# A change to a kernel

A Trainium2 kernel in raw Bass. Each change is traced through the code before it is run; then its result is given, and at the end why.

## The inputs

The reference program's inputs, by name, type and shape:

~~~text
x: float32 [64, 128, 256]
ctx_1024: float32 [64, 128, 256]
L0_xattn_igate_w: float32 [4, 768]
L0_xattn_igate_b: float32 [4]
L0_xattn_fgate_w: float32 [4, 768]
L0_xattn_fgate_b: float32 [4]
L0_xattn_out_w: float32 [256]
L0_ffn_weight: float32 [256, 256]
L1_xattn_Wq: float32 [256, 256]
L1_xattn_Wkv: float32 [256, 512]
L1_ffn_w_gate: float32 [1024, 256]
L1_ffn_w_up: float32 [1024, 256]
L1_ffn_w_down: float32 [256, 1024]
~~~

## The kernel

This version passes the check below. Parts that the changes do not touch are left out, as marked.

~~~python
from contextlib import ExitStack
import concourse.bass as bass
from concourse import mybir
P = 128
B = 64
E = 256
NH = 4
DH = E // NH
EC = E // P
GB = 4
NG = B // GB
INNER = 1024
IC = INNER // P
AUG = DH + 1
VG = E + 2 * NH + NH
BANKS = 8
SUM_BANK = (5, 0, 1, 5)
LN_EPS = 1e-5
# ... lines 19 to 26 stand in the diff
F32 = mybir.dt.float32
F16 = mybir.dt.float16
BF16 = mybir.dt.bfloat16
STAGES = ("GA", "T1", "F0", "DX", "MB", "QK", "T2", "SC", "UA", "WT", "UB", "O", "TQ", "VG", "TT")
# ... lines 31 to 37 left out
def half(b):
    return ("UA" if b < GB // 2 else "UB"), b % (GB // 2)
class Banks:
# ... lines 41 to 43 left out
        for i, use in enumerate(order):
            k = (start + i) % BANKS
            count[k] += 1
            self.at[use] = (k, count[k] + before)
# ... lines 48 to 54 stand in the diff
        def sem(name):
            return ctx.enter_context(nc.semaphore(name))
# ... lines 57 to 64 stand in the diff
        minus_half = sb("minus_half", [P, 16])
        pick = sb("pick", [96, 16, P], BF16)
        unpick = sb("unpick", [96, 16, P], BF16)
        below = sb("below", [P, 2])
        magic = sb("magic", [P, 1])
        zero = sb("zero", [P, 4])
        WX = sb("WX", [P, EC, VG])
        WGQ = sb("WGQ", [P, EC, 2 * NH])
# ... lines 73 to 88 stand in the diff
        orow = sb("orow", [1, E])
        xg = sb("xg", [P, 2, GB, E])
        cg = sb("cg", [P, 2, GB, E])
        qn = sb("qn", [P, GB, E])
        qcT = [sb(f"qcT{p}", [P, 2 * EC, GB, P]) for p in range(2)]
        keyT = [sb(f"keyT{p}", [P, EC, GB * P]) for p in range(2)]
# ... lines 95 to 112 left out
        C = sb("C", [P, GB, NH, P])
# ... lines 114 to 126 left out
        x1T = sb("x1T", [P, GB, E])
# ... lines 128 to 138 left out
        def flat(t):
            names = " ".join("abc"[:len(t.shape) - 1])
            return t[tuple(slice(None) for _ in t.shape)].rearrange(f"p {names} -> p ({names})")
        def rows(t, n, dt=F32):
            return flat(t).bitcast(dt).rearrange("p (r n) -> p r n", n=n) if dt != F32 else \
# ... lines 144 to 150 stand in the diff
        wload = [sem(f"wload{i}") for i in range(8)]
        consts = sem("consts")
        sel0 = sem("sel0")
        wprep = sem("wprep")
# ... lines 155 to 157 left out
        wcopy = sem("wcopy")
# ... lines 159 to 198 left out
        FB = 4
        fx = [xg[:, 0, :, :], xg[:, 1, :, :], cg[:, 0, :, :], cg[:, 1, :, :]]
        fn = raw[:, 0:GB, :]
        fr = raw[:, GB:2 * GB, :]
        famax = sb("famax", [P, FB])
        fainv = sb("fainv", [P, FB])
        fscale = sb("fscale", [P, FB])
# ... lines 206 to 221 stand in the diff
        hback = sb("hback", [P, FB])
        fy = nrm[:, 0:2, :]
        fo = [x1, x2]
        f_in = [sem(f"f_in{p}") for p in range(4)]
        f_out = [sem(f"f_out{p}") for p in range(2)]
        f_n = sem("f_n")
# ... lines 228 to 233 stand in the diff
        f_hstep = sem("f_hstep")
# ... lines 235 to 257 stand in the diff
        def schedule(eng, turn):
            turn(Banks(FIRST, 0, 0), 0, None, None, None, None, 0)
            turn(Banks(SECOND, len(FIRST), 0), 1, 0, None, None, None, 1)
            start = len(FIRST) + len(SECOND)
            turn(Banks(BODY, start, 0), 2, 1, 0, None, None, 0)
            turn(Banks(BODY, start, ROUNDS), 3, 2, 1, 0, None, 1)
            with eng.Fori(0, NG // 2 - 2) as j:
                for p in range(2):
                    z = 2 * j + p + 2
                    turn(Banks(BODY, start, z * ROUNDS), z + 2, z + 1, z, z - 1, z - 2, p)
            turn(Banks(NEXT, start, (NG - 2) * ROUNDS), None, NG - 1, NG - 2, NG - 3, NG - 4, 0)
            turn(Banks(LAST, start + len(NEXT), (NG - 2) * ROUNDS), None, None, NG - 1, NG - 2, NG - 3, 1)
        def closing(turn):
            turn(Banks([], 0, 0), None, None, None, NG - 1, NG - 2, 0)
        def feed_forward(eng, turn, first_phase=None):
            turn(0, 0, True, False)
            if first_phase is not None:
                closing(first_phase)
            with eng.Fori(0, NG // 4 - 1) as j:
                for p in range(4):
                    turn(4 * j + p + 1, (p + 1) % 4, False, False)
            for g in range(NG - 3, NG):
                turn(g, g % 4, False, g == NG - 1)
        @block.sync
        def _(sp):
            sp.dma_start(grow[0:NH, :], ig_w).then_inc(wload[0], 16)
            sp.dma_start(grow[NH:2 * NH, :], fg_w).then_inc(wload[0], 16)
            sp.dma_start(brow[:, 0:NH], ig_b.rearrange("(o n) -> o n", o=1)).then_inc(wload[0], 16)
            sp.dma_start(brow[:, NH:], fg_b.rearrange("(o n) -> o n", o=1)).then_inc(wload[0], 16)
            sp.dma_start(orow[:, :], out_w.rearrange("(o n) -> o n", o=1)).then_inc(wload[0], 16)
            sp.dma_start(WX[:, :, 0:E], wkv[:, E:].rearrange("(c p) n -> p c n", p=P)).then_inc(wload[0], 16)
            sp.dma_start(w_qk[:, 0:2, :], wq.rearrange("(c p) n -> p c n", p=P)).then_inc(wload[1], 16)
            sp.dma_start(w_qk[:, 2:4, :], wkv[:, 0:E].rearrange("(c p) n -> p c n", p=P)).then_inc(wload[1], 16)
            sp.dma_start(w_raw[0], w0.rearrange("(c p) n -> p c n", p=P)).then_inc(wload[2], 16)
            sp.dma_start(w_raw[1], w_gate.rearrange("(c p) n -> p c n", p=P)).then_inc(wload[3], 16)
            sp.dma_start(w_raw[2], w_up.rearrange("(c p) n -> p c n", p=P)).then_inc(wload[4], 16)
            sp.dma_start(xg[:, 0, :, :], grp(x, 0)).then_inc(x_in[0], 16)
            sp.dma_start(w_raw[3], w_down.rearrange("(c p) n -> p c n", p=P)).then_inc(wload[5], 16)
            sp.dma_start(cg[:, 0, :, :], grp(ctx_in, 0)).then_inc(c_in[0], 16)
            def store(g):
                sp.wait_ge(x3_ready, GB * g + GB)
                sp.dma_start(grp(out, g), x3[:, :, :]).then_inc(x_out, 16)
            def load(g, p):
                sp.wait_ge(vaug_ready, GB * (g - 1))
                sp.dma_start(cg[:, p, :, :], grp(ctx_in, g)).then_inc(c_in[p], 16)
            def load_x(g, p):
                sp.wait_ge(x1_ready, g - 1)
                sp.dma_start(xg[:, p, :, :], grp(x, g)).then_inc(x_in[p], 16)
            sp.dma_start(xg[:, 1, :, :], grp(x, 1)).then_inc(x_in[1], 16)
            sp.dma_start(cg[:, 1, :, :], grp(ctx_in, 1)).then_inc(c_in[1], 16)
            load(2, 0)
            load_x(2, 0)
            with sp.Fori(0, NG // 2 - 2) as j:
# ... lines 311 to 315 left out
            load(NG - 1, 1)
            store(NG - 4)
            load_x(NG - 1, 1)
            store(NG - 3)
            store(NG - 2)
            sp.wait_ge(x1_ready, NG)
# ... lines 322 to 342 stand in the diff
        def _(pe):
            pe.wait_ge(consts, 1)
            pe.wait_ge(wprep, 1)
            for c in range(EC):
                pe.transpose(ps[0][:, 8 * c:8 * c + 8], grow[:, c * P:(c + 1) * P], ident[0:8, 0:8])
                mm = pe.transpose(ps[0][:, 16 + 8 * c:24 + 8 * c], gsum[:, c * P:(c + 1) * P], ident[0:8, 0:8])
            mm.then_inc(wpe, 1)
            pe.matmul(ps[1][:, 0:8], ones[0:1, :], brow[:, :], start=True, stop=True)
            pe.matmul(ps[1][:, 128:128 + E], ones[0:1, :], orow[:, :], start=True, stop=True).then_inc(wpe, 1)
            pe.wait_ge(wload[1], 32)
            for w in range(2):
                for r in range(EC):
                    for c in range(EC):
                        mm = pe.transpose(ps[2 + w][:, c * E + r * P:c * E + (r + 1) * P],
                                          w_qk[:, 2 * w + r, c * P:(c + 1) * P], ident[:, :])
                mm.then_inc(wpe, 1)
            def total(n):
                pe.wait_ge(wprep, 2 + n)
                pe.matmul(ps[SUM_BANK[n]][:, 0:1], ones[:, :], part_abs[:, n:n + 1],
                          start=True, stop=True).then_inc(sums, 1)
            total(0)
            pe.wait_ge(wcopy, 4)
            for f in range(EC):
                for c in range(EC):
# ... lines 367 to 373 stand in the diff
                    total(n + 1)
                pe.wait_ge(tern, n + 1)
                for c in range(cols):
                    if done >= 2:
                        pe.wait_ge(wcopy, 5 + done - 1)
                    for r in range(rows_n):
                        src = (w_tern[n][:, r, c * P:(c + 1) * P] if n < 3 else
                               w_tern[n][:, 4 * r + c // 2, (c % 2) * P:(c % 2 + 1) * P])
                        mm = pe.transpose(pb[c % 2][:, r * P:(r + 1) * P], src, ident_h[:, :])
                    mm.then_inc(turned, 1)
                    done += 1
            pe.wait_ge(ready, 3)
            def turn(bank, n, m, z, y, w, p):
                q = 1 - p
                def open_(stage, i=0):
                    k, value = bank(stage, i)
                    pe.wait_ge(clear[k], value)
                    return ps[k]
                def shut(mm, stage, i=0):
                    mm.then_inc(full[bank(stage, i)[0]], 1)
# ... lines 394 to 396 left out
                for stage in STAGES:
                    if (stage, 0) not in bank.at:
                        continue
                    if stage == "QK":
                        pe.wait_ge(key_ready, m + 1)
                        for pair in range(GB // 2):
                            o = [open_("QK", 2 * pair + odd) for odd in range(2)]
                            for i in range(GB):
                                b, c = 2 * pair + i // 2, i % 2
                                mm = [pe.matmul(o[odd][:, i * P:(i + 1) * P],
                                                qcT[q][odd * DH:(odd + 1) * DH, EC + c, b, :],
                                                qcT[q][odd * DH:(odd + 1) * DH, c, b, :],
# ... lines 409 to 411 left out
                    if stage == "DX":
                        pe.wait_ge(spl_ready, m + 1)
                        for b in range(GB):
# ... lines 415 to 417 left out
                            for h in range(NH):
                                mm = pe.matmul(o[:, h * P:(h + 1) * P], unpick[:, 4 * b + h, :],
# ... lines 420 to 422 left out
                    if stage == "TQ":
                        for b in range(GB):
# ... lines 425 to 430 left out
                            for c in range(EC):
                                mm = pe.transpose(o[:, (2 + c) * P:(3 + c) * P],
                                                  cg[:, p, b, c * P:(c + 1) * P], ident[:, :])
                            shut(mm, "TQ", b)
                    if stage == "TT":
                        for r in range(EC):
                            o = open_("TT", r)
                            for c in range(EC):
                                mm = pe.matmul(o[:, :], GT[:, c, r * P:(r + 1) * P],
# ... lines 440 to 442 left out
                    if stage == "VG":
                        for b in range(GB):
# ... lines 445 to 449 left out
                            for c in range(EC):
                                mm = pe.matmul(o[:, E:E + 2 * NH], qcT[p][:, c, b, :], WGQ[:, c, :],
# ... lines 452 to 465 left out
                    if stage in ("UA", "UB"):
                        for b in range(GB):
# ... lines 468 to 475 left out
                            for h in range(NH):
                                mm = pe.matmul(o[:, h * AUG:(h + 1) * AUG], C[:, b, h, :],
                                               vaug[q][:, b, h, :], start=True, stop=True)
                            shut(mm, *half(b))
                    if stage in ("T1", "T2"):
                        for b in range(GB):
                            o = open_(stage, b)
                            pe.wait_ge(nrm_ready[stage == "T2"], GB * z + b + 1)
                            for c in range(EC):
                                mm = pe.transpose(o[:, c * P:(c + 1) * P], nrm[:, b, c * P:(c + 1) * P], ident[:, :])
                            shut(mm, stage, b)
                    if stage == "F0":
                        for b in range(GB):
                            o = open_("F0", b)
                            moved("T1", b)
                            for c in range(EC):
                                mm = pe.matmul(o[:, 0:E], x1T[:, b, c * P:(c + 1) * P], W0T[:, c, :],
                                               start=(c == 0), stop=(c == EC - 1))
                            shut(mm, "F0", b)
                    if stage == "SC":
                        for b in range(GB):
                            o = open_("SC", b)
                            moved("T2", b)
                            for c in range(EC):
                                mm = pe.matmul(o[:, 0:P], x2T[:, b, c * P:(c + 1) * P],
                                               keyT[p][:, c, b * P:(b + 1) * P],
                                               start=(c == 0), stop=(c == EC - 1))
                            shut(mm, "SC", b)
# ... lines 504 to 508 left out
                    if stage == "O":
                        for b in range(GB):
                            o = open_("O", b)
                            moved("WT", b)
                            shut(pe.matmul(o[:, 0:E], ewT[:, b, :], vg[p][:, b, 0:E],
# ... lines 514 to 571 stand in the diff
            act.wait_ge(wpe, 1)
            for c in range(EC):
                act.activation(WGQ[:, c, :], ps[0][:, 8 * c:8 * c + 8], ACT.Copy, scale=8.0)
                a = act.activation(WX[:, c, E:E + 8], ps[0][:, 16 + 8 * c:24 + 8 * c], ACT.Copy)
            a.then_inc(wcopy, 1)
            act.wait_ge(wpe, 2)
            act.activation(gate_bias[:, :], ps[1][:, 0:8], ACT.Copy)
            act.activation(head_scale[:, :], ps[1][:, 128:128 + E], ACT.Copy, bias=1.0).then_inc(wcopy, 1)
            for w in range(2):
                act.wait_ge(wpe, 3 + w)
                act.activation(w_qkT[:, 2 * w:2 * w + 2, :], ps[2 + w][:, :].rearrange("p (c n) -> p c n", c=2),
                               ACT.Copy).then_inc(wcopy, 1)
# ... lines 584 to 590 stand in the diff
                    done += 1
                    act.wait_ge(turned, done)
                    dst = (W0T[:, c, :] if n == 0 else WGU[:, c, n - 1, :] if n < 3 else WD[:, c, :])
                    act.activation(dst, pb[c % 2][:, 0:(E if n in (0, 3) else INNER)], ACT.Copy).then_inc(wcopy, 1)
            act.wait_ge(wcopy, 19)
            act.sem_inc(ready, 1)
            def turn(bank, n, m, z, y, w, p):
                q = 1 - p
                def filled(stage, i=0):
                    k, value = bank(stage, i)
                    act.wait_ge(full[k], value)
                    return ps[k], clear[k]
# ... lines 603 to 609 stand in the diff
                    act.wait_ge(shift_ready[1], y + 1)
                    if not isinstance(y, int) or y > 0:
                        act.wait_ge(f_r, GB * y)
                    for b in range(GB):
# ... lines 614 to 621 stand in the diff
                    if stage == "F0" and y is not None:
                        normalise_rows()
                    if stage == "T2" and w is not None:
                        store_rows()
                    if stage == "GA":
                        o, done = filled("GA")
                        act.activation(ncs[:, :], o[0:96, P:2 * P], ACT.Copy)
                        act.activation(am[:, 0, :], o[0:96, 0:P], ACT.Copy).then_inc(done, 1)
                    if stage in ("T1", "T2"):
                        for b in range(GB):
                            o, done = filled(stage, b)
                            act.activation((x1T if stage == "T1" else x2T)[:, b, :], o[:, 0:E], ACT.Copy).then_inc(done, 1)
# ... lines 634 to 641 left out
                    if stage == "SC":
                        for b in range(GB):
                            o, done = filled("SC", b)
                            act.wait_ge(maxed, GB * z + b + 1)
                            act.activation(ew[:, b, :], o[:, 0:P], ACT.Exp, bias=negmax[:, b:b + 1],
                                           accum_out=esum[:, b:b + 1]).then_inc(done, 1)
                    if stage == "TQ":
                        act.wait_ge(shift_ready[0], n + 1)
                        for b in range(GB):
                            act.activation(qn[:, b, :], xg[:, p, b, :], ACT.Identity, scale=rs[0][:, b:b + 1],
                                           bias=shift[0][:, b:b + 1]).then_inc(qn_ready, 1)
                        for b in range(GB):
                            o, done = filled("TQ", b)
                            act.activation(qcT[p][:, :, b, :], o[:, :].rearrange("p (c s) -> p c s", c=4),
                                           ACT.Copy).then_inc(done, 1)
                    if stage in ("UA", "UB"):
                        for b in range(GB):
                            if half(b)[0] != stage:
                                continue
                            o, done = filled(*half(b))
                            v = o[:, 0:NH * AUG].rearrange("p (h d) -> p h d", h=NH)
                            act.activation(us[:, b, :, :], v, ACT.Copy)
                            act.activation(usq[:, b, :, :], v[:, :, 0:DH], ACT.Square).then_inc(done, 1)
                    if stage == "WT":
                        for b in range(GB):
                            o, done = filled("WT", b)
                            act.activation(ewT[:, b, :], o[:, 0:P], ACT.Copy).then_inc(done, 1)
                    if stage == "TT":
                        for r in range(EC):
                            o, done = filled("TT", r)
                            act.activation(keyT[p][:, r, :], o[:, :], ACT.Copy).then_inc(done, 1)
                        k, value = bank("TT", EC - 1)
                        act.wait_ge(clear[k], value + 1)
                        act.sem_inc(key_ready, 1)
                    if stage == "VG":
                        for b in range(GB):
                            o, done = filled("VG", b)
                            act.activation(vg[p][:, b, :], o[:, 0:VG], ACT.Copy).then_inc(done, 1)
                            if y is not None:
                                scale_row(b)
                        act.wait_ge(gstep, 4 * n + 3)
                        act.activation(gexp[:, :, :], gabs[:, :, :], ACT.Exp, scale=-1.0).then_inc(g_exp, 1)
                        act.wait_ge(g_exp, n + 1)
                        act.activation(glog[:, :, :], gexp[:, :, :], ACT.Ln, bias=1.0).then_inc(g_log, 1)
                if w is not None and z is None:
                    normalise_rows()
                    store_rows()
                if y is not None and n is None:
                    for b in range(GB):
                        scale_row(b)
# ... lines 692 to 733 stand in the diff
            pool.memset(below[:, :], -1.0)
            pool.memset(ident_h[:, :], 0.0)
# ... lines 736 to 743 stand in the diff
            pool.memset(unpick[:, :, :], 0.0)
            pool.memset(nlf[:, :, :], 0.0)
            pool.memset(igr[:, :, :], 0.0)
            for p in range(2):
                pool.memset(vaug[p][:, :, :, DH:AUG], 1.0)
            for c in range(EC):
                last = pool.memset(WX[:, c, E + 2 * NH:VG], 0.0)
            last.then_inc(sel0, 1)
# ... lines 752 to 755 left out
            for c in range(EC):
                for k in range(2):
                    last = pool.memset(WX[k * DH:(k + 1) * DH, c, E + 2 * NH + 2 * c + k:E + 2 * NH + 2 * c + k + 1],
                                       1.0 / DH)
            last.then_inc(sel0, 1)
            pool.wait_ge(sel0, 3)
            n = 3
            for m in (ident, ident_h):
# ... lines 764 to 776 left out
            pool.sem_inc(ready, 1)
# ... lines 778 to 780 left out
            def shifts(k, i, group):
# ... lines 782 to 784 left out
                pool.tensor_tensor(shift[k][:, :], zero[:, 0:GB], shift[k][:, :],
                                   ALU.subtract).then_inc(shift_ready[k], 1)
            def cut(bank, pair):
                for b in (2 * pair, 2 * pair + 1):
                    k, value = bank("DX", b)
                    hold("pool", pool, clear[k], value + 1)
                    pool.affine_select(out=D[:, b, :, :], in_=D[:, b, :, :], compare_op=ALU.is_ge, fill=0.0,
                                       base=0, pattern=[[0, NH], [1, P]], channel_multiplier=-1).then_inc(d_cut, 1)
            def turn(bank, n, m, z, y, w, p):
                if m is not None:
                    cut(bank, 0)
                if z is not None:
                    power(2, z)
                if m is not None:
                    cut(bank, 1)
                def scale_heads(b):
                    k, value = bank(*half(b))
# ... lines 802 to 805 left out
                if m is not None:
                    scale_heads(0)
                    scale_heads(1)
                if n is not None:
                    power(0, n)
                    shifts(0, 0, n)
                if m is not None:
# ... lines 813 to 816 left out
                if z is not None:
                    power(3, z)
                    shifts(1, 3, z)
                if m is not None:
                    power(1, m)
                if n is not None:
                    for b in range(GB):
                        k, value = bank("VG", b)
                        pool.wait_ge(clear[k], value + 1)
# ... lines 826 to 862 stand in the diff
            dve.wait_ge(wload[0], 96)
            dve.tensor_tensor(gsum[:, :], grow[:, E:2 * E], grow[:, 2 * E:3 * E], ALU.add).then_inc(wprep, 1)
            chain = [0]
# ... lines 866 to 869 left out
            def statistics(i, src, group):
                for b in range(GB):
                    dve.bn_stats(st[i][:, b, :], src[:, b, :]).then_inc(stats[i], 1)
                hold("dve", dve, stats[i], GB * group + GB)
# ... lines 874 to 876 left out
                dve.tensor_scalar(ve[i][:, :], mv[i][:, :, 1], LN_EPS, 64.0 if i == 0 else 1.0,
                                  ALU.add, ALU.mult).then_inc(veps[i], 1)
            def part_sum(n):
                dve.wait_ge(wload[2 + n], 16)
                dve.tensor_reduce(part_abs[:, n:n + 1], w_raw[n], AX.XY, ALU.add,
                                  apply_absolute_value=True).then_inc(wprep, 1)
            part_sum(0)
            for n, count in enumerate((E * E, INNER * E, INNER * E, INNER * E)):
# ... lines 885 to 890 left out
                link(dve.tensor_scalar(mean_abs[:, n:n + 1], ps[SUM_BANK[n]][:, 0:1], 1.0 / count, Q_EPS,
                                       ALU.mult, ALU.max))
                link(dve.reciprocal(mean_inv[:, n:n + 1], mean_abs[:, n:n + 1]))
                link(dve.tensor_scalar(w_raw[n], w_raw[n], mean_inv[:, n:n + 1], ROUND, ALU.mult, ALU.add))
                link(dve.tensor_scalar(w_raw[n], w_raw[n], ROUND, 1.0, ALU.subtract, ALU.min))
                if n == 3:
                    dve.wait_ge(turned, 2)
# ... lines 898 to 905 stand in the diff
            dve.sem_inc(ready, 1)
            def normalise(i, dst, src, group, done):
                dve.wait_ge(rstd[i], group + 1)
                for b in range(GB):
                    dve.tensor_scalar(dst[:, b, :], src[:, b, :], mv[i][:, b, 0:1], rs[i][:, b:b + 1],
                                      ALU.subtract, ALU.mult).then_inc(done, 1)
            def turn(bank, n, m, z, y, w, p):
                q = 1 - p
                def filled(stage, i=0):
                    k, value = bank(stage, i)
                    dve.wait_ge(full[k], value)
                    return ps[k], clear[k]
# ... lines 918 to 927 left out
                if m is not None:
# ... lines 929 to 934 left out
                    dve.scalar_tensor_tensor(out=r1[:, :, :], in0=hi_b[:, :, :], scalar=below[0:96, 0:1],
                                             in1=am[:, :, :], op0=ALU.mult, op1=ALU.add).then_inc(sstep, 1)
# ... lines 937 to 939 left out
                    dve.scalar_tensor_tensor(out=spl[q][:, :, :], in0=mid_b[:, :, :], scalar=below[0:96, 1:2],
                                             in1=r1[:, :, :], op0=ALU.mult, op1=ALU.add).then_inc(spl_ready, 1)
                    dve.tensor_tensor(mT[:, :], ncs[0:16, :], am[0:16, 1, :], ALU.subtract).then_inc(m_ready, 1)
                if z is not None:
                    for b in range(GB):
                        o, done = filled("F0", b)
                        dve.scalar_tensor_tensor(out=x2[:, b, :], in0=o[:, 0:E], scalar=mean_abs[:, 0:1],
                                                 in1=x1[:, b, :], op0=ALU.mult, op1=ALU.add).then_inc(done, 1)
# ... lines 948 to 955 left out
                if y is not None:
                    dve.wait_ge(f_am, y + 1)
                    dve.tensor_scalar(fscale[:, :], famax[:, :], Q_EPS, None, ALU.max).then_inc(f_sc, 1)
                if m is not None:
                    cut_product(0)
                if y is not None:
                    dve.wait_ge(f_sc, 3 * y + 1)
                    dve.reciprocal(fainv[:, :], fscale[:, :]).then_inc(f_sc, 1)
# ... lines 964 to 970 left out
                if z is not None:
# ... lines 972 to 977 left out
                    dve.reciprocal(einv[:, :], esum[:, :]).then_inc(inved, 1)
# ... lines 979 to 981 left out
                if m is not None:
                    for b in range(GB):
                        moved(*half(b))
                        dve.tensor_reduce(hvar[:, 4 * b:4 * b + 4], usq[:, b, :, :], AX.X, ALU.add).then_inc(u_copied, 1)
# ... lines 986 to 991 left out
                    dve.tensor_scalar(hn[:, :], he[:, :], NORM_EPS, 1e18, ALU.add, ALU.min).then_inc(hchain, 1)
# ... lines 993 to 997 left out
                    dve.tensor_tensor(hsum[:, :], hvar[:, :], he[:, :], ALU.add).then_inc(hchain, 1)
                    dve.wait_ge(hchain, 5 * m + 5)
                    dve.tensor_scalar(hv[:, :], hsum[:, :], 1.0 / DH, None, ALU.mult).then_inc(h_var, 1)
                if z is not None:
# ... lines 1002 to 1004 left out
                    for b in range(GB):
                        o, done = filled("O", b)
                        dve.scalar_tensor_tensor(out=x3[:, b, :], in0=o[:, 0:E], scalar=einv[:, b:b + 1],
                                                 in1=x2[:, b, :], op0=ALU.mult, op1=ALU.add).then_inc(done, 1)
                    moved("O", GB - 1)
                    dve.sem_inc(x3_ready, GB)
                    statistics(3, x3, z)
                if m is not None:
# ... lines 1013 to 1018 left out
                    dve.tensor_tensor(x1[:, :, :], xg[:, q, :, :], hh[:, :, :], ALU.add).then_inc(x1_ready, 1)
# ... lines 1020 to 1022 left out
                if n is not None:
                    moved("VG", GB - 1)
                    dve.tensor_tensor(gates[:, :, :], vg[p][:, :, E:E + 2 * NH],
                                      gate_bias[:, :].unsqueeze(1).broadcast_to([P, GB, 2 * NH]),
                                      ALU.add).then_inc(gstep, 1)
# ... lines 1028 to 1031 left out
                    dve.tensor_copy(igr[:, :, 0:16].rearrange("p k (b h) -> p k b h", b=GB),
                                    gates[:, :, 0:NH].unsqueeze(1).broadcast_to(rep)).then_inc(g_ready, 1)
                    dve.tensor_scalar(gneg[:, :, :], gneg[:, :, :], 0.0, None, ALU.max).then_inc(gstep, 1)
                if n is not None:
                    dve.wait_ge(gstep, 4 * n + 4)
                    dve.wait_ge(g_log, n + 1)
                    dve.tensor_tensor(nlf[:, :, 0:16].rearrange("p k (b h) -> p k b h", b=GB),
                                      gneg[:, :, :].unsqueeze(1).broadcast_to(rep),
                                      glog[:, :, :].unsqueeze(1).broadcast_to(rep), ALU.add).then_inc(g_ready, 1)
                if m is not None:
                    normalise(1, nrm, x1, m, nrm_ready[0])
            schedule(dve, turn)
            dve.sem_inc(phase1, 1)
            def scales(g, p):
                dve.wait_ge(fsc1, 2 * g + 2)
                dve.tensor_copy(fback[:, p, :, :], back[:, bass.ds(g * FB, FB), :]).then_inc(f_back, 1)
            def ffn_mul(i, s, g, p):
                if s == 0:
                    dve.wait_ge(f_back, g + 1)
                dve.wait_ge(u_full, i + 1)
# ... lines 1052 to 1074 stand in the diff
                    i = FB * g + s
                    ffn_mul(i, s, g, p % 2)
                    row_scale(i, s)
                    if s == 1 and not last:
                        scales(g + 1, 1 - p % 2)
            feed_forward(dve, ffn_turn, turn)
# ... lines 1081 to 1084 left out
def kernel(**inputs):
# ... lines 1086 to 1091 left out
    for name in _INS:
        a = _np.ascontiguousarray(inputs[name])
        arrays[f"in_{name}_dram"] = a
        args.append(nc.dram_tensor(f"in_{name}_dram", a.shape, _mybir.dt.from_np(a.dtype), kind="ExternalInput").ap())
    for i, (shape, dtype) in enumerate(_OUTS):
        dt = _mybir.dt.from_np(_np.dtype(dtype))
        args.append(nc.dram_tensor(f"out_{i}_dram", shape, dt, kind="ExternalOutput").ap())
# ... lines 1099 to 1101 left out
~~~

## The check

Each version is built for the chip and then run in the instruction-level simulator with its race detector on. The run must end, and the outputs must be finite and agree with the reference within bounds. A version can fail by a data race, a semaphore race, a deadlock, NaN or inf, wrong values, a read of memory that it has not written, or a refusal by the build. The simulator fills memory that was never written with NaN and refuses most reads of bytes that still belong to an earlier tile.

## Change 1, to the kernel above

~~~diff
--- before.py
+++ after.py
@@ -19,8 +19,6 @@
 NORM_EPS = 1e-8
 Q_EPS = 1e-5
 ROUND = 12582912.0
-OFFSET = 1536.0
-CODE = 8388608.0 + 0x6600
 ALU = mybir.AluOpType
 ACT = mybir.ActivationFunctionType
 AX = mybir.AxisListType
@@ -48,7 +46,7 @@
     def __call__(self, stage, i=0):
         return self.at[(stage, i)]
 def build(nc, x, ctx_in, ig_w, ig_b, fg_w, fg_b, out_w, w0, wq, wkv, w_gate, w_up, w_down, out):
-    rows_q = nc.dram_tensor("rows_q", [B, P, E], F32, kind="Internal").ap()
+    rows_q = nc.dram_tensor("rows_q", [B, P, E], BF16, kind="Internal").ap()
     with ExitStack() as ctx:
         def sb(name, shape, dt=F32):
             return ctx.enter_context(nc.sbuf_tensor(name, shape, dt))
@@ -57,8 +55,7 @@
         banks = ctx.enter_context(nc.psum_tensor("bank", [P, BANKS, 512], F32))
         ps = [banks[:, k, :] for k in range(BANKS)]
         ident = sb("ident", [P, P])
-        ident_h = sb("ident_h", [P, P], F16)
-        offset_h = sb("offset_h", [P, P], F16)
+        ident_h = sb("ident_h", [P, P], BF16)
         upto = sb("upto", [P, P])
         before = sb("before", [P, P])
         ones = sb("ones", [P, P])
@@ -73,16 +70,15 @@
         gate_bias = sb("gate_bias", [P, 2 * NH])
         GT = sb("GT", [P, EC, E])
         W0T = sb("W0T", [P, EC, E])
-        WGU = sb("WGU", [P, EC, 2, INNER], F16)
-        WD = sb("WD", [P, IC, E], F16)
-        WDsum = sb("WDsum", [P, E], F16)
+        WGU = sb("WGU", [P, EC, 2, INNER], BF16)
+        WD = sb("WD", [P, IC, E], BF16)
         head_scale = sb("head_scale", [P, E])
         mean_abs = sb("mean_abs", [P, 4])
         mean_inv = sb("mean_inv", [P, 4])
         part_abs = sb("part_abs", [P, 4])
         raw = sb("raw", [P, 8, E])
         wtmp = sb("wtmp", [P, 8, E])
-        wtern = sb("wtern", [P, 8, E], F16)
+        wtern = sb("wtern", [P, 8, E], BF16)
         grow = sb("grow", [2 * NH, 3 * E])
         gsum = sb("gsum", [2 * NH, E])
         brow = sb("brow", [1, 2 * NH])
@@ -144,7 +140,7 @@
                 flat(t).rearrange("p (r n) -> p r n", n=n)
         w_qk, w_qkT = x1T, hh
         w_raw = [x2T[:, 0:2, :], raw[:, :, :], rows(D, E), rows(C, E)]
-        halves = rows(wtmp, E, F16)
+        halves = rows(wtmp, E, BF16)
         w_tern = [wtern[:, 0:2, :], halves[:, 0:8, :], halves[:, 8:16, :], wtern[:, :, :]]
         full = [sem(f"full{k}") for k in range(BANKS)]
         clear = [sem(f"clear{k}") for k in range(BANKS)]
@@ -206,16 +202,13 @@
         fs127 = sb("fs127", [P, FB])
         back = sb("back", [P, B, 2])
         fback = sb("fback", [P, 2, FB, 2])
-        fq = [flat(qcT[k // 2]).rearrange("p (i n) -> p i n", i=2)[:, k % 2, :].rearrange("p (s e) -> p s e", s=FB)
-              for k in range(4)]
-        fq_low = [t.bitcast(F16).rearrange("p s (e w) -> p s e w", w=2)[:, :, :, 0] for t in fq]
-        fqT = sb("fqT", [P, 2, EC, P], F16)
+        fq = sb("fq", [P, FB, E], BF16)
+        fqT = sb("fqT", [P, FB, EC, P], BF16)
         fsil = flat(D).rearrange("p (i n) -> p i n", i=2)
         fh = flat(C).rearrange("p (i n) -> p i n", i=2)
         fhr = flat(wtmp).rearrange("p (i n) -> p i n", i=2)
-        fhr_low = fhr.bitcast(F16).rearrange("p i (n w) -> p i n w", w=2)[:, :, :, 0]
-        fhT = sb("fhT", [P, 2, INNER], F16)
-        fhT_words = fhT[:, :, :].bitcast(F32)
+        fhq = sb("fhq", [P, 2, INNER], BF16)
+        fhT = sb("fhT", [P, FB, IC, P], BF16)
         hmax = sb("hmax", [P, FB])
         hstep7 = sb("hstep7", [P, FB])
         hscale = sb("hscale", [P, FB])
@@ -228,6 +221,7 @@
         f_am = sem("f_am")
         f_sc = sem("f_sc")
         f_r = sem("f_r")
+        f_q = sem("f_q")
         q_out = sem("q_out")
         f_back = sem("f_back")
         f_hm = sem("f_hm")
@@ -235,23 +229,22 @@
         f_hs = sem("f_hs")
         f_hback = sem("f_hback")
         f_hr = sem("f_hr")
+        f_hq = sem("f_hq")
         f_y = sem("f_y")
         f_done = sem("f_done")
         fsc1 = sem("fsc1")
-        wdsum = sem("wdsum")
-        t_full, t_clear = sem("t_full"), sem("t_clear")
+        x_turned = [sem(f"x_turned{s}") for s in range(FB)]
+        h_turned = [sem(f"h_turned{s}") for s in range(FB)]
         g_full, g_clear = sem("g_full"), sem("g_clear")
         u_full, u_clear = sem("u_full"), sem("u_clear")
-        h_full, h_clear = sem("h_full"), sem("h_clear")
         o_full, o_clear = sem("o_full"), sem("o_clear")
         phase1 = sem("phase1")
-        held = {"dve": sem("held_dve"), "pool": sem("held_pool")}
+        held = {"dve": sem("held_dve"), "pool": sem("held_pool"), "sp": sem("held_sp")}
         def hold(name, eng, semaphore, value):
             eng.wait_ge(semaphore, value)
             eng.sem_inc(held[name], 1)
-        bG, bU, bT, bH, bO = 0, 2, 4, 5, 6
+        bG, bU, bO = 0, 2, 4
         gate, up = (banks[:, k:k + 2, :].rearrange("p k n -> p (k n)") for k in (bG, bU))
-        bank_t, bank_h = ps[bT].bitcast(F16), ps[bH].bitcast(F16)
         block = ctx.enter_context(nc.Block())
         def grp(t, g):
             return t[bass.ds(g * GB, GB), :, :].rearrange("b s e -> s b e")
@@ -322,21 +315,39 @@
             sp.wait_ge(vaug_ready, GB * NG)
             sp.wait_ge(x_out, 16 * (NG - 1))
             sp.wait_ge(q_out, 16 * (NG - 2) + 16)
+            def rows_turned(b, s):
+                sp.dma_start_transpose(fqT[:, s, :, :], rows_q[b, :, :] if isinstance(b, int) else
+                                       rows_q[bass.ds(b, 1), :, :].rearrange("o s e -> (o s) e")).then_inc(x_turned[s], 16)
+            def product_turned(i, s):
+                hold("sp", sp, f_hq, i + 1)
+                sp.dma_start_transpose(fhT[:, s, :, :], fhq[:, s % 2, :]).then_inc(h_turned[s], 16)
+            for b in range(FB):
+                rows_turned(b, b)
             for g in range(4):
-                sp.dma_start(fq[g], grp(rows_q, g)).then_inc(f_in[g], 16)
                 sp.dma_start(fx[g], grp(out, g)).then_inc(f_in[g], 16)
             store(NG - 1)
-            sp.wait_ge(f_r, GB * NG)
-            sp.dma_start(grp(rows_q, NG - 1), fr).then_inc(q_out, 16)
+            sp.wait_ge(f_q, NG + 1)
+            sp.dma_start(grp(rows_q, NG - 1), fq[:, :, :]).then_inc(q_out, 16)
             sp.wait_ge(q_out, 16 * NG + 16)
             def turn(g, p, first, last):
-                if not first and not (isinstance(g, int) and g + 3 >= NG):
-                    q = (p + 3) % 4
-                    sp.dma_start(fq[q], grp(rows_q, g + 3)).then_inc(f_in[q], 16)
-                    sp.dma_start(fx[q], grp(out, g + 3)).then_inc(f_in[q], 16)
-                sp.wait_ge(f_done, FB * g + FB)
-                sp.dma_start(grp(out, g), fo[p % 2][:, :, :]).then_inc(f_out[p % 2], 16)
+                for s in range(FB):
+                    i = FB * g + s
+                    if not last:
+                        hold("sp", sp, u_full, i + 1)
+                        rows_turned(i + FB, s)
+                    if s > 1 or not first:
+                        product_turned(i - 2, (s + 2) % FB)
+                    if s == FB - 1 and not first:
+                        sp.wait_ge(f_done, FB * g + 2)
+                        sp.dma_start(grp(out, g - 1), fo[(p + 1) % 2][:, :, :]).then_inc(f_out[(p + 1) % 2], 16)
+                        if not (isinstance(g, int) and g + 3 >= NG):
+                            q = (p + 3) % 4
+                            sp.dma_start(fx[q], grp(out, g + 3)).then_inc(f_in[q], 16)
             feed_forward(sp, turn)
+            product_turned(B - 2, 2)
+            product_turned(B - 1, 3)
+            sp.wait_ge(f_done, B + 2)
+            sp.dma_start(grp(out, NG - 1), fo[1][:, :, :]).then_inc(f_out[1], 16)
             for p in range(2):
                 sp.wait_ge(f_out[p], 8 * NG + 16)
         @block.tensor
@@ -367,7 +378,7 @@
                     mm = pe.matmul(ps[4][:, f * E:(f + 1) * E], w_qkT[:, 2 + c, f * P:(f + 1) * P],
                                    w_qkT[:, c, :], start=(c == 0), stop=(c == EC - 1))
             mm.then_inc(wpe, 1)
-            pb = [ps[6][:, :].bitcast(F16), ps[7][:, :].bitcast(F16)]
+            pb = [ps[6][:, :].bitcast(BF16), ps[7][:, :].bitcast(BF16)]
             done = 0
             for n, (rows_n, cols) in enumerate(((2, 2), (8, 2), (8, 2), (2, 8))):
                 if n < 3:
@@ -514,58 +525,32 @@
                                            start=True, stop=True), "O", b)
             schedule(pe, turn)
             pe.wait_ge(phase1, 2)
-            def quant_t(i, s, g, p):
-                if s == 0:
-                    pe.wait_ge(f_in[p], 8 * (g - p) + 32)
-                pe.wait_ge(t_clear, i + 1)
-                for c in range(EC):
-                    mm = pe.transpose(bank_t[:, c * P:(c + 1) * P], fq_low[p][:, s, c * P:(c + 1) * P], ident_h[:, :])
-                mm.then_inc(t_full, 1)
-            def gate_up(i, s):
-                pe.wait_ge(t_clear, i + 2)
+            def gate_up(i, s, g):
+                pe.wait_ge(x_turned[s], 16 * g + 16)
                 for which, (k, clear_k, full_k) in enumerate(((bG, g_clear, g_full), (bU, u_clear, u_full))):
                     pe.wait_ge(clear_k, i + 1)
                     for half in range(2):
                         for c in range(EC):
-                            mm = pe.matmul(ps[k + half], fqT[:, s % 2, c, :],
+                            mm = pe.matmul(ps[k + half], fqT[:, s, c, :],
                                            WGU[:, c, which, half * 512:(half + 1) * 512],
                                            start=(c == 0), stop=(c == EC - 1))
                     mm.then_inc(full_k, 1)
-            def product_rows(i, s):
-                pe.wait_ge(f_hr, i + 1)
-                pe.wait_ge(h_clear, i + 1)
+            def down(i, s, g):
+                pe.wait_ge(o_clear, i + 5)
+                pe.wait_ge(h_turned[s], 16 * g + 16)
                 for c in range(IC):
-                    mm = pe.transpose(bank_h[:, c * P:(c + 1) * P], fhr_low[:, s % 2, c * P:(c + 1) * P], ident_h[:, :])
-                mm.then_inc(h_full, 1)
-            def down(i, s):
-                pe.wait_ge(o_clear, i + 1)
-                o = ps[bO + s % 2]
-                pe.matmul(o[:, 0:E], offset_h[:, :], WDsum[:, :], start=True, stop=False)
-                pe.wait_ge(h_clear, i + 2)
-                for c in range(IC):
-                    mm = pe.matmul(o[:, 0:E], fhT[:, s % 2, c * P:(c + 1) * P], WD[:, c, :],
-                                   start=False, stop=(c == IC - 1))
+                    mm = pe.matmul(ps[bO + s][:, 0:E], fhT[:, s, c, :], WD[:, c, :],
+                                   start=(c == 0), stop=(c == IC - 1))
                 mm.then_inc(o_full, 1)
-            quant_t(0, 0, 0, 0)
-            pe.wait_ge(wdsum, 2)
             def ffn_turn(g, p, first, last):
                 for s in range(FB):
                     i = FB * g + s
-                    gate_up(i, s)
-                    if s < FB - 1:
-                        quant_t(i + 1, s + 1, g, p)
-                    elif not last:
-                        quant_t(i + 1, 0, g + 1, (p + 1) % 4)
-                    if s > 1 or not first:
-                        product_rows(i - 2, s + 2)
-                    if s > 2 or not first:
-                        down(i - 3, s + 1)
+                    gate_up(i, s, g)
+                    if not first:
+                        down(i - 4, s, g - 1)
             feed_forward(pe, ffn_turn)
-            product_rows(B - 2, 2)
-            down(B - 3, 1)
-            product_rows(B - 1, 3)
-            down(B - 2, 2)
-            down(B - 1, 3)
+            for s in range(FB):
+                down(B - FB + s, s, NG - 1)
         @block.scalar
         def _(act):
             act.preload_act_table_set("natural_log_exp_and_others")
@@ -584,7 +569,7 @@
             act.wait_ge(wpe, 5)
             act.activation(GT[:, :, :], ps[4][:, :].rearrange("p (c n) -> p c n", c=2), ACT.Copy,
                            scale=1.0 / 16.0).then_inc(wcopy, 1)
-            pb = [ps[6][:, :].bitcast(F16), ps[7][:, :].bitcast(F16)]
+            pb = [ps[6][:, :].bitcast(BF16), ps[7][:, :].bitcast(BF16)]
             done = 0
             for n, cols in enumerate((2, 2, 2, 8)):
                 for c in range(cols):
@@ -603,7 +588,7 @@
                 def scale_row(b):
                     if b == 0:
                         act.wait_ge(f_sc, 3 * y + 3)
-                        act.wait_ge(q_out, 16 * y + 16)
+                        act.wait_ge(f_q, y + 1)
                     act.activation(fr[:, b, :], fn[:, b, :], ACT.Identity, scale=fs127[:, b:b + 1],
                                    bias=magic[:, 0:1]).then_inc(f_r, 1)
                 def normalise_rows():
@@ -614,8 +599,8 @@
                         act.activation(fn[:, b, :], x3[:, b, :], ACT.Identity, scale=rs[3][:, b:b + 1],
                                        bias=shift[1][:, b:b + 1]).then_inc(f_n, 1)
                 def store_rows():
-                    act.wait_ge(f_r, GB * w + GB)
-                    act.dma_start(grp(rows_q, w), fr).then_inc(q_out, 16)
+                    act.wait_ge(f_q, w + 2)
+                    act.dma_start(grp(rows_q, w), fq[:, :, :]).then_inc(q_out, 16)
                 for stage in STAGES:
                     if (stage, 0) not in bank.at:
                         continue
@@ -692,42 +677,39 @@
             schedule(act, turn)
             act.sem_inc(phase1, 1)
             act.wait_ge(phase1, 2)
-            def quantised_t(i, s):
-                act.wait_ge(t_full, i + 1)
-                act.activation(fqT[:, s % 2, :, :], bank_t[:, 0:E].rearrange("p (c t) -> p c t", c=EC),
-                               ACT.Copy, bias=-OFFSET).then_inc(t_clear, 1)
             def silu(i, s, g, p):
                 if s == 0:
                     act.wait_ge(f_back, g + 1)
                 act.wait_ge(g_full, i + 1)
                 act.activation(fsil[:, s % 2, :], gate, ACT.Silu, scale=fback[:, p, s % FB, 0:1]).then_inc(g_clear, 1)
-            def product_t(i, s):
-                act.wait_ge(h_full, i + 1)
-                act.activation(fhT_words[:, s % 2, :], ps[bH], ACT.Copy).then_inc(h_clear, 1)
+            def whole(i, s, g):
+                if s > 1:
+                    act.wait_ge(h_turned[s - 2], 16 * g + 16)
+                elif not isinstance(g, int) or g > 0:
+                    act.wait_ge(h_turned[s + 2], 16 * g)
+                act.wait_ge(f_hr, i + 1)
+                act.activation(fhq[:, s % 2, :], fhr[:, s % 2, :], ACT.Copy, bias=-ROUND).then_inc(f_hq, 1)
             def scale_out(i, s):
                 act.wait_ge(f_hback, i + 1)
                 act.wait_ge(o_full, i + 1)
-                if not isinstance(i, int) or i > 1:
-                    act.wait_ge(f_done, i - 1)
-                act.activation(fy[:, s % 2, :], ps[bO + s % 2][:, 0:E], ACT.Identity,
-                               scale=hback[:, s % FB:s % FB + 1]).then_inc(o_clear, 1)
-            quantised_t(0, 0)
+                act.wait_ge(f_done, i + 1)
+                act.activation(fy[:, s % 2, :], ps[bO + s][:, 0:E], ACT.Identity,
+                               scale=hback[:, s:s + 1]).then_inc(o_clear, 1)
             def ffn_turn(g, p, first, last):
                 for s in range(FB):
                     i = FB * g + s
                     silu(i, s, g, p % 2)
-                    if s < FB - 1 or not last:
-                        quantised_t(i + 1, s + 1)
-                    if s > 1 or not first:
-                        product_t(i - 2, s + 2)
-                    if s > 2 or not first:
-                        scale_out(i - 3, s + 1)
+                    if s > 1:
+                        whole(i - 2, s - 2, g)
+                    elif not first:
+                        whole(i - 2, s + 2, g - 1)
+                    if not first:
+                        scale_out(i - 4, s)
             feed_forward(act, ffn_turn, turn)
-            product_t(B - 2, 2)
-            scale_out(B - 3, 1)
-            product_t(B - 1, 3)
-            scale_out(B - 2, 2)
-            scale_out(B - 1, 3)
+            whole(B - 2, 2, NG - 1)
+            whole(B - 1, 3, NG - 1)
+            for s in range(FB):
+                scale_out(B - FB + s, s)
         @block.gpsimd
         def _(pool):
             pool.memset(ident[:, :], 0.0)
@@ -736,8 +718,7 @@
             pool.memset(upto[:, :], 1.0)
             pool.memset(before[:, :], 1.0)
             pool.memset(minus_half[:, :], -0.5)
-            pool.memset(magic[:, :], CODE)
-            pool.memset(offset_h[:, :], -OFFSET)
+            pool.memset(magic[:, :], ROUND)
             pool.memset(zero[:, :], 0.0)
             pool.memset(ones[:, :], 1.0)
             pool.memset(pick[:, :, :], 0.0)
@@ -826,37 +807,40 @@
                         mean = vg[p][:, b, E + 2 * NH:VG].unsqueeze(2).broadcast_to([P, NH, DH])
                         pool.tensor_tensor(vaug[p][:, b, :, 0:DH], cg[:, p, b, :].rearrange("p (h d) -> p h d", h=NH),
                                            mean, ALU.subtract).then_inc(vaug_ready, 1)
+                if y is not None:
+                    pool.wait_ge(f_r, GB * y + GB)
+                    pool.wait_ge(q_out, 16 * y + 16)
+                    pool.tensor_tensor(fq[:, :, :], fr[:, :, :],
+                                       magic[:, 0:1].unsqueeze(1).broadcast_to([P, GB, E]),
+                                       ALU.subtract).then_inc(f_q, 1)
             schedule(pool, turn)
             def scale_back(i, s):
                 if not isinstance(i, int) or i > 3:
-                    pool.wait_ge(o_clear, i - 1)
+                    pool.wait_ge(o_clear, i + 1)
                 hold("pool", pool, f_hstep, i + 1)
-                pool.tensor_scalar(hback[:, s % FB:s % FB + 1], hstep7[:, s % FB:s % FB + 1], mean_abs[:, 3:4], 1.0,
+                pool.tensor_scalar(hback[:, s:s + 1], hstep7[:, s:s + 1], mean_abs[:, 3:4], 1.0,
                                    ALU.mult, ALU.mult).then_inc(f_hback, 1)
             def ffn_round(i, s):
                 if not isinstance(i, int) or i > 1:
-                    pool.wait_ge(h_full, i - 1)
+                    pool.wait_ge(f_hq, i - 1)
                 hold("pool", pool, f_hs, i + 1)
-                pool.tensor_scalar(fhr[:, s % 2, :], fh[:, s % 2, :], hscale[:, s % FB:s % FB + 1], CODE,
+                pool.tensor_scalar(fhr[:, s % 2, :], fh[:, s % 2, :], hscale[:, s:s + 1], ROUND,
                                    ALU.mult, ALU.add).then_inc(f_hr, 1)
             def ffn_out(i, s, g, p):
                 if s == 0:
                     pool.wait_ge(f_out[p % 2], 8 * (g - p % 2) + 16)
-                    pool.wait_ge(f_in[p], 8 * (g - p) + 32)
-                pool.wait_ge(o_clear, i + 3)
+                    pool.wait_ge(f_in[p], 4 * (g - p) + 16)
+                pool.wait_ge(o_clear, i + 5)
                 pool.tensor_tensor(fo[p % 2][:, s, :], fy[:, s % 2, :], fx[p][:, s, :], ALU.add).then_inc(f_done, 1)
             def ffn_turn(g, p, first, last):
                 for s in range(FB):
                     i = FB * g + s
+                    if not first:
+                        ffn_out(i - 4, s, g - 1, (p - 1) % 4)
+                    ffn_round(i, s)
                     scale_back(i, s)
-                    ffn_round(i, s)
-                    if s > 2:
-                        ffn_out(i - 3, s - 3, g, p)
-                    elif not first:
-                        ffn_out(i - 3, s + 1, g - 1, (p - 1) % 4)
-            pool.wait_ge(phase1, 2)
-            feed_forward(pool, ffn_turn)
-            for s in range(1, FB):
+            feed_forward(pool, ffn_turn, turn)
+            for s in range(FB):
                 ffn_out(B - FB + s, s, NG - 1, 3)
         @block.vector
         def _(dve):
@@ -898,8 +882,9 @@
                 dve.tensor_scalar(w_tern[n], w_raw[n], -1.0, None, ALU.max).then_inc(tern, 1)
             for k in range(BANKS):
                 dve.sem_inc(clear[k], 1)
-            for freed, spare in ((t_clear, 1), (g_clear, 1), (u_clear, 1), (h_clear, 1), (o_clear, 2)):
+            for freed, spare in ((g_clear, 1), (u_clear, 1), (o_clear, 4), (f_done, 2)):
                 dve.sem_inc(freed, spare)
+            dve.sem_inc(f_q, 1)
             dve.sem_inc(q_out, 16)
             for p in range(2):
                 dve.sem_inc(f_out[p], 16)
@@ -1052,23 +1037,19 @@
                 dve.wait_ge(g_clear, i + 2)
                 if not isinstance(i, int) or i > 1:
                     dve.wait_ge(f_hr, i - 1)
-                dve.scalar_tensor_tensor(out=fh[:, s % 2, :], in0=up, scalar=fback[:, p, s % FB, 1:2],
+                dve.scalar_tensor_tensor(out=fh[:, s % 2, :], in0=up, scalar=fback[:, p, s, 1:2],
                                          in1=fsil[:, s % 2, :], op0=ALU.mult, op1=ALU.mult).then_inc(u_clear, 1)
                 dve.wait_ge(u_clear, i + 2)
-                dve.tensor_reduce(hmax[:, s % FB:s % FB + 1], fh[:, s % 2, :], AX.X, ALU.max,
+                dve.tensor_reduce(hmax[:, s:s + 1], fh[:, s % 2, :], AX.X, ALU.max,
                                   apply_absolute_value=True).then_inc(f_hm, 1)
             def row_scale(i, s):
                 dve.wait_ge(f_hm, i + 1)
                 if not isinstance(i, int) or i > 3:
                     dve.wait_ge(f_hback, i - 3)
-                dve.tensor_scalar(hstep7[:, s % FB:s % FB + 1], hmax[:, s % FB:s % FB + 1], Q_EPS, 1.0 / 127.0,
+                dve.tensor_scalar(hstep7[:, s:s + 1], hmax[:, s:s + 1], Q_EPS, 1.0 / 127.0,
                                   ALU.max, ALU.mult).then_inc(f_hstep, 1)
                 dve.wait_ge(f_hstep, i + 1)
-                dve.reciprocal(hscale[:, s % FB:s % FB + 1], hstep7[:, s % FB:s % FB + 1]).then_inc(f_hs, 1)
-            dve.wait_ge(wcopy, 19)
-            dve.tensor_reduce(x1T[:, 0, :], WD[:, :, :].rearrange("p c e -> p e c"), AX.X, ALU.add).then_inc(wdsum, 1)
-            dve.wait_ge(wdsum, 1)
-            dve.tensor_copy(WDsum[:, :], x1T[:, 0, :]).then_inc(wdsum, 1)
+                dve.reciprocal(hscale[:, s:s + 1], hstep7[:, s:s + 1]).then_inc(f_hs, 1)
             scales(0, 0)
             def ffn_turn(g, p, first, last):
                 for s in range(FB):
~~~

### Trace

**Step 1, the hunks in order.**
- Constants: `OFFSET` and `CODE` go; `ROUND` stays.
- `rows_q`: F32 to BF16 in DRAM.
- `ident_h`, `WGU`, `WD`, `wtern`, `halves`: F16 to BF16; `offset_h`, `WDsum` go.
- `fq` becomes its own `[P, FB, E]` BF16; `fqT`, `fhT` get four slots; new `fhq`, two slots.
- Semaphores: new `f_q`, `f_hq`, `x_turned[4]`, `h_turned[4]`, `held_sp`; gone `t_*`, `h_full`, `h_clear`, `wdsum`. `bO` is 4, banks 4 to 7.
- SP: `dma_start_transpose` of rows and products, new store and load order.
- PE: `quant_t`, `product_rows` go; `gate_up` and `down` get new waits; `down` runs four rows late.
- ACT: `fr` and `store_rows` wait on `f_q`; `whole` writes `fhq`; `scale_out` runs four rows late.
- Pool: rounding to `fq`; `ffn_out` four rows late; `turn` also runs as the closing phase.
- DVE: initial increments `(o_clear, 4)`, `(f_done, 2)`, `f_q` 1; the `WDsum` block goes.

**Step 2, rows into `fq` and DRAM.** `f_q` starts at 1. Pool for group y waits `f_r` at 4y+4 and `q_out` at 16y+16. With the initial 16, that means stores 0 to y-1 have landed, so `fq` is free. ACT's `scale_row` waits `f_q` at y+1, so Pool has read the previous `fr`. `store_rows` waits `f_q` at w+2, group w rounded. Only one store is ever in flight on `q_out`. For y=15 Pool needs `q_out` 256, that is store 14, which ACT issues in its closing turn before `scale_row`. These lines close the chain.

**Step 3, does SP's wait for the last group hang?** SP waits `f_q` at 17 before its turn 0. That needs Pool's closing turn, after Pool's turn 0, and ACT's closing turn, after ACT's turn 0. In turn 0, PE's `gate_up` 0 to 3 uses the four `rows_turned` issued earlier on SP. ACT's `whole(0,0,0)` and `whole(1,1,0)` skip the `h_turned` wait. Pool's `ffn_round(2)` and `(3)` need `f_hq` 1 and 2, which those two calls give. `scale_back` skips its wait up to row 3. No `down` runs because of `if not first`. So turn 0 finishes without SP, the closing turn follows, and `f_q` reaches 17. No cycle here.

**Step 4, the row transposes.** The wait for `q_out` at 240 covers groups 0 to 13, so rows 0 to 3 are in DRAM; 272 later covers the rest. Slot s is rewritten with row i+4 after `u_full` i+1, when the PE has read slot s for row i. The skill's DMA page requires 2-byte data, an SBUF destination and HWDGE for the transpose; BF16 into `fqT` from SP meets these. All transposes sit on SP, so the page's two-stream corruption warning is not met. `x_turned[s]` at 16g+16 counts one transpose per group.

**Step 5, product rows.** `whole(i)` writes `fhq` slot i%2 after row i-2 is transposed: for s=2 it waits `h_turned[0]` at 16g+16, for s=0 it waits `h_turned[2]` at 16g. `fhT` slot i%4 must have been read by `down(i-4)` first. Pool runs `ffn_out(i-4)` before `ffn_round(i)`, and `ffn_out` follows `scale_out`, which follows `down`. The reuse is ordered, provided that `down` runs.

**Step 6, does `down` run?** The lines are `pe.wait_ge(o_clear, i + 5)` and `pe.wait_ge(h_turned[s], 16 * g + 16)`, then matmuls into `ps[bO + s]`, then `mm.then_inc(o_full, 1)`. There are four output banks and `o_clear` starts at 4. Row j reuses the bank of row j-4, so it needs j-3 completed `scale_out` calls, a value of 4 + (j-3) = j+1. The line asks for j+5, four higher.

By hand, the first call is at g=1, s=0: `i` is 4, so `down(0, 0, 0)` waits `o_clear` at 5. The increments of `o_clear` in the printed lines are DVE's initial 4 and the one at the end of `scale_out`. A fifth must come from `scale_out(0)`. That is called by ACT in the same step as `scale_out(i - 4, s)` and waits `act.wait_ge(o_full, i + 1)`, so `o_full` at 1. `o_full` is incremented only by `down`, so at 1 it is `down(0)` itself. PE waits for ACT and ACT waits for PE.

Can `o_clear` be read with another meaning? `ffn_out` also waits `o_clear` at i+5, and there it is right: 4 + (i+1) says that `scale_out(i)` has been done before `fy` is added. `scale_back` waits i+1, meaning `scale_out(i-4)` done. The value in `down` is that of a consumer of the result, not of a writer of the bank. Before the change, `down` waited i+1 with a start of 2, i-1 evacuations, which fits two banks.

**Step 7, the reach of the stall.** PE stops at `down(0)` after `gate_up(4)`. ACT stops at `scale_out(0)`, Pool at `ffn_out(0)`, which needs `o_clear` 5. SP's later steps need `u_full` 6 and never get it. Nothing else raises `o_clear`, and the wait stands in straight program order on PE, so every schedule stops there.

**Step 8, remaining places.** `f_in` at 4(g-p)+16 counts one load per group: g=4, p=0 gives 32, two loads. `f_done` starts at 2, so SP's wait at 4g+2 covers group g-1 and ACT's i+1 covers `ffn_out(i-2)`, the `fy` slot. `f_out` ends at 144, which is 16 plus eight stores. `fhr` reuse waits `f_hq` at i-1, `whole(i-2)`. The PE transposes of the weights keep equal dtype in `ident_h`, source and the bank view. The growth of about 10 KiB per partition cannot be totalled, since allocations are left out.

**Step 9, weighing.** No race or refusal is shown before the wait in `down`. The hang is certain on every order: `down(0)` needs `scale_out(0)`, which needs `down(0)`. The forecast is a deadlock at the first `down` of the feed-forward phase.

Verdict before the run: it deadlocks (chance of passing: 3 in 100).

### Result

The version deadlocked.

~~~text
DeadlockException: Deadlock detected!
simulate(): machine quiescent with 6 timeline(s) still parked — deadlock:
  Core 0: PE waits for ACT, ACT waits for PE.
  The program has branches, so an instruction said to be still to come may never run.
  Core 0: PE is stuck at I-6593 (FusedRegOps, just before kernel.py:542): o_clear (Sem223) is 4 and must be >= 5. ACT I-3675 (Activation, kernel.py:696) would add 1, but comes 1 instruction after I-3674, where ACT is stuck; 31 more instructions would add to it.
  Core 0: ACT is stuck at I-3674 (EventSemaphore, just before kernel.py:696): o_full (Sem222) is 0 and must be >= 1. PE I-2179 (Matmult, kernel.py:542) would add 1, but comes 8 instructions after I-6593, where PE is stuck; 31 more instructions would add to it.
  Core 0: DVE is stuck at I-6107 (RegisterAlu, just before kernel.py:1040): u_full (Sem220) is 5 and must be >= 6. PE I-2165 (Matmult, kernel.py:534) adds 1 on each pass of its loop, and PE is stuck in that loop at I-6593; 27 more instructions would add to it.
  Core 0: PL is stuck at I-4487 (TensorTensor, kernel.py:834): o_clear (Sem223) is 4 and must be >= 5. ACT I-3675 (Activation, kernel.py:696) would add 1, but comes 1 instruction after I-3674, where ACT is stuck; 31 more instructions would add to it.
  Core 0: SP is stuck at I-206 (EventSemaphore, just before kernel.py:319): u_full (Sem220) is 5 and must be >= 6. PE I-2165 (Matmult, kernel.py:534) adds 1 on each pass of its loop, and PE is stuck in that loop at I-6593; 27 more instructions would add to it.
~~~

## Trying a fix

Step 6 found it: PE at `down(0)` needs `o_clear` 5 and sees 4, while ACT needs `o_full` 1 and sees 0. The writer's threshold must be `i + 1`, one spare credit per output bank. The same value is right in `ffn_out`, a consumer.

~~~diff
--- before.py
+++ after.py
@@ -537,5 +537,5 @@
                     mm.then_inc(full_k, 1)
             def down(i, s, g):
-                pe.wait_ge(o_clear, i + 5)
+                pe.wait_ge(o_clear, i + 1)
                 pe.wait_ge(h_turned[s], 16 * g + 16)
                 for c in range(IC):
~~~

Rows 0 to 3 take the four initial credits, and row 4 needs `o_clear` 5, which `scale_out(0)` gives one row step earlier, so the cycle is gone and bank reuse stays ordered. The risk lies in what never ran: slot reuse of `fhT` and `fhq`, the `f_done` counts and the product transposes. Their counts close by hand, but the output values are untested, so some doubt remains. Chance of passing: 84 in 100.

The patched version passed the check.

The pass confirms that the wait at `i + 1` cures the cycle and gives up nothing of the change; the patched version was not run on a chip. No other printed place needs mending. The text of the try errs in three things. `ffn_out`, a consumer, does not take the value `i + 1`: it keeps `i + 5`, the start of 4 plus the evacuations of rows 0 to i. `scale_out(0)` stands four row steps before `down(4)`, not one. The product transposes and `fhq` reuse had begun: SP had passed `product_turned(2)`, and ACT had passed `whole(2)`, which rewrites slot 0.

## Why change 1 failed

The rule comes from the code: a writer needs its bank emptied, so its threshold is the starting count plus all evacuations, counted in row order over every bank, up to and including that of the row which last used its bank. Before the change, a start of 2 and a wait of `i + 1` for two banks met this rule. A chip would hang too, because the wait can never be met; the Trainium skill's page on debugging hangs names unsatisfiable semaphore waits as a usual cause.

The trace in hindsight. The forecast was right, and step 6 decided it. The message also bears out step 7 on where PE, ACT, SP and Pool stop; DVE, which step 7 does not place, waits for `u_full` at 6. It settles step 3, since SP had already passed its wait for `f_q` at 17 and stood inside the loop.

The space total that step 8 left open, because allocations are left out, is settled as far as the build goes: the failing version was built and simulated, and the patched version passed. The trace named no second fault, and the run of the patched version showed none.

To carry over. When a pool of slots, such as PSUM banks, changes size or its freeing semaphore gets a new starting count, recompute the writer's wait as the start plus the evacuations needed before reuse, and the reader's wait separately. Check by hand that the first writer can pass on the starting count alone.
